# A change to a kernel

A Trainium2 kernel in raw Bass. Each change is traced through the code before it is run; then its result is given, and at the end why.

## The inputs

From the reference program:

~~~python
kernel_name = 'mk_decoder_preln_d1_seqx_r2_9cd521'
~~~

The reference program's inputs, by name, type and shape:

~~~text
x: float32 [2, 2048, 512]
ctx_1024: float32 [2, 77, 512]
mask_BxS2_ik0: int32 [2, 77]
L0_attn_Wq: float32 [1024, 512]
L0_attn_Wk: float32 [1024, 512]
L0_attn_Wv: float32 [1024, 512]
L0_attn_Wo: float32 [512, 1024]
L0_attn_rel_bias: float32 [32, 16]
L0_xattn_Wq: float32 [512, 512]
L0_xattn_bq: float32 [512]
L0_xattn_Wk: float32 [512, 512]
L0_xattn_bk: float32 [512]
L0_xattn_Wv: float32 [512, 512]
L0_xattn_bv: float32 [512]
L0_xattn_Wo: float32 [512, 512]
L0_xattn_bo: float32 [512]
L0_ffn_routing_token: float32 [512]
L0_ffn_gamma_light: float32 [512]
L0_ffn_w1_light: float32 [512, 256]
L0_ffn_b1_light: float32 [256]
L0_ffn_w2_light: float32 [256, 512]
L0_ffn_b2_light: float32 [512]
L0_ffn_gamma_heavy: float32 [512]
L0_ffn_w1_heavy: float32 [512, 2048]
L0_ffn_b1_heavy: float32 [2048]
L0_ffn_w2_heavy: float32 [2048, 512]
L0_ffn_b2_heavy: float32 [512]
~~~

## The kernel

This version passes the check below. Parts that the changes do not touch are left out, as marked.

~~~python
from contextlib import ExitStack
import concourse.bass as bass
from concourse import mybir
F32 = mybir.dt.float32
F32R = mybir.dt.float32r
I32 = mybir.dt.int32
U32 = mybir.dt.uint32
ALU = mybir.AluOpType
ACT = mybir.ActivationFunctionType
AX = mybir.AxisListType
P = 128
NB, S, D = 2, 2048, 512
H, DK = 16, 64
INNER = H * DK
KT = D // P
NT = S // P
BUCKETS, MAX_DIST = 32, 128
EPS = 1e-5
NH = NB * H
QW = 1024
QBLK = S // QW
STEPS = QBLK * NT
GROUPS = STEPS // 2
HALF_GROUPS = GROUPS // QBLK
NEAR = 3 * P
RT = 512
FAR_AFTER, FAR_BEFORE = BUCKETS // 2 - 1, BUCKETS - 1
PT_RING = 4
BLOCKS = S // 512
LOOKBACK = 2 * P
def near_columns(step):
    qb, kt = divmod(step, NT)
    first = (kt - 1) * P
    a = max(first, qb * QW, 0)
    b = min(first + NEAR, (qb + 1) * QW)
    return (a - qb * QW, b - qb * QW, a - first) if a < b else None
def segments(step):
    qb, kt = divmod(step, NT)
    near = near_columns(step)
    if near is None:
        return [(0, QW, "after" if kt * P < qb * QW else "before")]
    a, b, _ = near
    parts = [(0, a, "before"), (b, QW, "after"), (a, b, "near")]
    return [p for p in parts if p[0] < p[1]]
NEAR_STEPS = [s for s in range(STEPS) if near_columns(s)]
N_NEAR = len(NEAR_STEPS)
TERMS = [(k, i, j) for k in range(KT) for i, j in ((0, 0), (0, 1), (1, 0))]
PROJ_GROUPS = {4 * tb + 1 + i: (tb, 4 * i, 4 * i + 4) for tb in (0, 2) for i in range(3)}
PROJ_GROUPS.update({4 * tb + 2 + i: (tb, 6 * i, 6 * i + 6) for tb in (1, 3) for i in range(2)})
EVAC_GROUPS = {4 * tb + 3: tb for tb in range(BLOCKS)}
SPLIT_GROUPS = {4 * (tb + 1) % GROUPS: tb for tb in range(BLOCKS)}
FIRST_MAX, LAST_MAX = 3, 2
SUM_GROUPS = {13: 0, 5: 1}
RECIP_GROUPS = {14: 0, 6: 1}
CONTEXT_STEPS = {31: 0, 15: 1}
PART = QW // P
QUARTERS = 4
QUARTER, QP = QW // QUARTERS, P // QUARTERS
FILLS_MAX, FILLS_SCORE = 16 * 2 * BLOCKS, 16 * (3 * BLOCKS + 1)
def max_tile(g):
    if g <= LAST_MAX:
        return 0, NT - 1 - LAST_MAX + g
    return 1, g - FIRST_MAX
def attention(nc, io, scr):
    with ExitStack() as c:
        def sb(name, shape, dt=F32):
            return c.enter_context(nc.sbuf_tensor(name, shape, dt))
        def sem(name):
            return nc.alloc_semaphore(name)
# ... lines 70 to 72 left out
        QA, KA, QB, KX = range(4)
# ... lines 74 to 100 left out
        rconst = sb("rconst", [H, 4])
        x_in = c_q[:, 0:2 * D].rearrange("p (a d) -> p a d", d=D)
        xn = c_q[:, 2 * D:4 * D].rearrange("p (a d) -> p a d", d=D)
        v_out = c_k[:, :].rearrange("p (a n) -> p a n", n=INNER)
        bucket = c_d[0:BUCKETS, 0:RT]
        rtab = c_d[0:H, RT:2 * RT]
        wv_in = probs[:, :, :].rearrange("p a (b n) -> p (a b) n", n=1024)
        wv_hi = stacks[:, 1, 0:2, :].rearrange("p a (b n) -> p (a b) n", n=1024)
        wv_lo = stacks[:, 0, 0:2, :].rearrange("p a (b n) -> p (a b) n", n=1024)
        ps = c.enter_context(nc.psum_tensor("ps", [P, 8, 512], F32))
        SC, PV, PB, MX = 0, 4, 5, 6
        def proj_bank(m, tb):
            return (PB, SC + 3, SC + 2, SC + 1)[tb] if isinstance(m, int) and m == 0 else PB
        def max_bank(n, qt, pair):
            early = isinstance(n, int) and n < 0
            return (MX, SC, SC + 2)[(2 * qt + pair) % 3] if early else MX
        names = """const_ready consts_in bias_max bias_table bias_mm bias_stored wv_in wv_hi wv_lo stat
            moment rstd1 rstd2 xn turned xhi xlo vps vout w_in w_hi w_split
            proj q_hi k_own k_hi q_lo step step_hi step_lo fill_max fill_score
            maxed max_done neg_ready neg_stored neg_in
            scored biased exped summed pved summ sum_out spread recip recip_stored recip_in
            ctx_raw ctx near_tab held ctx_stored zeros lead""".split()
        s = {n: sem("a_" + n) for n in names}
        for n in ("x_in", "vstored", "v_in", "near_in", "far_in"):
            s[n] = (sem(f"a_{n}_0"), sem(f"a_{n}_1"))
        s["xn_stored"] = tuple(sem(f"a_xn_stored_{q}") for q in range(NT // 4))
        s["xn_ready"] = tuple(sem(f"a_xn_ready_{q}") for q in range(BLOCKS))
        block = c.enter_context(nc.Block())
        x_rows = io["x"].rearrange("b (t p) d -> (b t) p d", p=P)
        scr_v = scr["v"].rearrange("b h p t e -> (b h) p t e")
        scr_ctx = scr["ctx"].rearrange("b h e s -> (b h) e s")
        def past(engine, name, value):
            if not isinstance(value, int) or value > 0:
                engine.wait_ge(name, value)
        def heads(engine, head):
            head(-2, -1, 0)
            head(-1, -1, 1)
            head(0, 0, 0)
            with engine.Fori(0, NH // 2 - 2) as j:
                head(j * 2 + 1, j, 1)
                head(j * 2 + 2, j + 1, 0)
            for n in range(NH - 3, NH):
                head(n, n // 2, n % 2)
        def parts(n):
            inside = not isinstance(n, int)
            carry = inside or n > 0
            own = inside or n >= 0
            nxt = inside or -1 <= n < NH - 1
            prep = inside or n < NH - 2
            return carry, own, nxt, prep
        def has_max(n, g):
            _, own, nxt, _ = parts(n)
            return own if g <= LAST_MAX else nxt
        @block.gpsimd
        def _(pool):
# ... lines 156 to 164 left out
            pool.affine_select(out=ident[:], in_=ident[:], compare_op=ALU.not_equal, fill=1.0, base=0,
                               pattern=[[-1, P]], channel_multiplier=1).then_inc(s["const_ready"], 1)
            with pool.Fori(0, NB) as b:
                for t in range(NT):
                    g = b * NT + t
                    pool.wait_ge(s["rstd1"], g + 1)
                    pool.tensor_tensor(rstd[:, t % 2, 1:2], rstd[:, t % 2, 0:1], expo[:], ALU.pow).then_inc(s["rstd2"], 1)
            def context(n, qb):
                pool.wait_ge(s["recip_in"], 64 * n + 32 * qb + 32)
                pool.wait_ge(s["ctx_raw"], 2 * n + qb + 1)
                pool.tensor_tensor(ctx_out[:], ctx_out[:], sums[:], ALU.mult).then_inc(s["ctx"], 1)
            def head(n, k, side):
                carry, own, nxt, prep = parts(n)
                if prep:
                    pool.wait_ge(s["w_hi"], n + 3)
                    pool.tensor_tensor(w_lo[:], w_in[:], w_hi[:].bitcast(F32), ALU.subtract).then_inc(s["w_split"], 1)
                if not own:
                    return
                for st in range(STEPS):
                    qb, kt = divmod(st, NT)
                    if st in CONTEXT_STEPS:
                        of = CONTEXT_STEPS[st]
                        if of == 0 or carry:
                            context(n if of == 0 else n - 1, of)
                    if kt == 0:
                        continue
                    pool.wait_ge(s["exped"], n * STEPS + st + 1)
                    pr = probs[:, st % PT_RING, :]
                    if kt == 1:
                        past(pool, s["sum_out"], 2 * n + qb - 1)
                        pool.tensor_tensor(acc[:, qb, :], probs[:, (st - 1) % PT_RING, :], pr, ALU.add).then_inc(s["summed"], 2)
                    else:
                        pool.wait_ge(s["summed"], n * STEPS + st)
                        pool.tensor_tensor(acc[:, qb, :], acc[:, qb, :], pr, ALU.add).then_inc(s["summed"], 1)
            heads(pool, head)
            context(NH - 1, 1)
        @block.sync
        def _(sp):
            sp.dma_start(rb_in[:], io["rel_bias"]).then_inc(s["consts_in"], 16)
            sp.dma_start(bucket, io["bucket"]).then_inc(s["consts_in"], 16)
            sp.dma_start(rb_t[:], io["rel_bias_t"]).then_inc(s["consts_in"], 16)
            sp.dma_start(wv_in, io["wv"]).then_inc(s["wv_in"], 16)
            sp.dma_start(w_in[:], io["wqk"][0]).then_inc(s["w_in"], 16)
            for n in s["xn_stored"] + s["vstored"]:
                sp.sem_inc(n, 1)
            def store_rows(group):
                cols = slice(group * 512, (group + 1) * 512)
                sp.wait_ge(s["xlo"], group * 4 + 4)
                sp.dma_start(scr["xn"][0][:, :, cols], xn_hi[:, :, cols].bitcast(F32)).then_inc(s["xn_stored"][group], 16)
                sp.dma_start(scr["xn"][1][:, :, cols], xn_lo[:, :, cols].bitcast(F32)).then_inc(s["xn_stored"][group], 16)
            def norms(b, batch):
                for t in range(NT):
                    if b or t >= 2:
                        sp.wait_ge(s["xn"], b * NT + t - 1)
                    sp.dma_start(x_in[:, t % 2, :], x_rows[batch * NT + t]).then_inc(s["x_in"][t % 2], 16)
                    if b == 0 and t % 4 == 2 and t > 2:
                        store_rows(t // 4 - 1)
                    if b == 1 and t == 1:
                        store_rows(NT // 4 - 1)
            norms(0, 1)
            sp.wait_ge(s["bias_table"], 2)
            sp.dma_start(scr["rtab"], rtab).then_inc(s["bias_stored"], 16)
            sp.dma_start(scr["rconst"], rconst[:]).then_inc(s["bias_stored"], 16)
            sp.wait_ge(s["bias_stored"], 32)
            sp.dma_start(scr["near"], bass.AP(scr["rtab_h"], P - 1, [[RT, H], [-1, P], [1, NEAR]])).then_inc(s["near_tab"], 16)
            norms(1, 0)
            sp.wait_ge(s["near_tab"], 16)
            for side in range(2):
                sp.wait_ge(s["vstored"][side], NB * 16 * NT // 2 + 1)
            for q in range(BLOCKS):
                sp.sem_inc(s["xn_ready"][q], 32)
            def guard(m, side, half):
                sp.wait_ge(s["neg_ready"], 2 * m + half + 1)
                sp.sem_inc(s["held"], 1)
                past(sp, s["neg_in"], 16 * (2 * m + half))
                sp.dma_start(scr["neg"][half].rearrange("(p t) -> p t", p=P), neg_max[:, half * 8:half * 8 + 8].bitcast(F32)).then_inc(s["neg_stored"], 16)
                sp.wait_ge(s["neg_stored"], 32 * m + 16 * half + 16)
                sp.dma_start(stacks[0:1, side, QB, half * QW:(half + 1) * QW].bitcast(F32).rearrange("o (t p) -> o t p", p=P),
                             scr["neg"][half].rearrange("(o p t) -> o t p", o=1, p=P), allow_slow_non_contiguous=True).then_inc(s["neg_in"], 16)
# ... lines 244 to 271 left out
            def store_ctx(n, qb):
                sp.wait_ge(s["ctx"], 2 * n + qb + 1)
                for half in range(2):
                    q0 = qb * QW + half * 512
                    sp.dma_start(scr_ctx[n, :, q0:q0 + 512], ctx_out[64 * half:64 * half + 64, :]).then_inc(s["ctx_stored"], 16)
            def xn_block(tb, reload):
                if reload:
                    cols = slice(tb * 512, (tb + 1) * 512)
                    sp.wait_ge(s["proj"], 4 * H - BLOCKS + tb + 1)
                    sp.dma_start(xn_hi[:, :, cols].bitcast(F32), scr["xn"][0][:, :, cols]).then_inc(s["xn_ready"][tb], 16)
                    sp.dma_start(xn_lo[:, :, cols].bitcast(F32), scr["xn"][1][:, :, cols]).then_inc(s["xn_ready"][tb], 16)
                else:
                    sp.sem_inc(s["xn_ready"][tb], 32)
            def head(n, side, h_next=None, h_weights=None, reload=False):
# ... lines 286 to 292 left out
                if h_weights is not None:
                    sp.wait_ge(s["w_split"], n + 3)
                    sp.dma_start(w_in[:], io["wqk"][h_weights]).then_inc(s["w_in"], 16)
                    xn_block(0, reload)
                if own:
# ... lines 298 to 314 left out
            head(0, 0, 1, 3)
            with sp.Fori(0, H // 2 - 2) as j:
                n = j * 2 + 1
                head(n, 1, n + 1, n + 3)
# ... lines 319 to 321 left out
            head(H - 1, 1, 0, 2)
            with sp.Fori(0, H // 2 - 2) as j:
                n = j * 2 + H
                head(n, 0, j * 2 + 1, j * 2 + 3)
                head(n + 1, 1, j * 2 + 2, j * 2 + 4)
            head(NH - 4, 0, H - 3, H - 1)
            head(NH - 3, 1, H - 2)
            head(NH - 2, 0, H - 1)
            head(NH - 1, 1)
            divisors(NH - 1, 1)
            store_ctx(NH - 1, 1)
            sp.wait_ge(s["ctx_stored"], NH * QBLK * 32)
        @block.tensor
        def _(pe):
            pe.wait_ge(s["consts_in"], 48)
            pe.matmul(ps[0:H, MX, :], rb_in[:], bucket, start=True, stop=True).then_inc(s["bias_mm"], 1)
            pe.wait_ge(s["const_ready"], 1)
            w, xs = (w_hi, w_lo), (xn_hi, xn_lo)
            with pe.Fori(0, NB) as b:
                def turn(t):
                    g = b * NT + t
                    pe.wait_ge(s["xn"], g + 1)
                    if t >= 2:
                        pe.wait_ge(s["xlo"], g - 1)
                    for k in range(KT):
                        mm = pe.transpose(ps[:, t % 2, k * P:(k + 1) * P], xn[:, t % 2, k * P:(k + 1) * P], ident[:])
                    mm.then_inc(s["turned"], 1)
                def values(t):
                    g = b * NT + t
                    pe.wait_ge(s["xlo"], g + 1)
                    if t == 0:
                        pe.wait_ge(s["wv_lo"], 1)
                    for half in range(2):
                        v = 2 * t + half
                        if v >= 4:
                            pe.wait_ge(s["vout"], b * (2 * NT) + v - 3)
                        for at, (k, i, j) in enumerate(TERMS):
                            mm = pe.matmul(ps[:, 2 + v % 4, :], xs[i][:, k, t * P:(t + 1) * P],
                                           (wv_hi, wv_lo)[j][:, k, half * 512:(half + 1) * 512],
                                           start=at == 0, stop=at == len(TERMS) - 1)
                        mm.then_inc(s["vps"], 1)
                for t in range(NT + 1):
                    if t < NT:
                        turn(t)
                    if t >= 1:
                        values(t - 1)
            def project(m, tb, first, end):
                if first == 0:
                    if not (isinstance(m, int) and m == 0):
                        past(pe, s["step_lo"], 4 * m + tb)
                    if tb == 1:
                        past(pe, s["sum_out"], 2 * (m - 2))
                    if tb == 3:
# ... lines 375 to 384 left out
            def max_half(n, side, g, pair, i):
                late, qt = max_tile(g)
                m, mside = (n + 1, 1 - side) if late else (n, side)
                if i == 0:
                    if late and g == FIRST_MAX and pair == 0:
                        pe.wait_ge(s["fill_max"], FILLS_MAX * (m + 1))
                    if isinstance(n, int) and n < 0:
                        past(pe, s["max_done"], 2 * qt + pair - 2)
                    else:
                        past(pe, s["max_done"], NT * 2 * m + 2 * qt + pair)
                kc = 2 * pair + i
# ... lines 396 to 399 left out
            def score(side, st, half, kind):
                qb, kt = divmod(st, NT)
                keys = slice(kt * P, (kt + 1) * P)
                q = slice(qb * QW + half * 512, qb * QW + half * 512 + 512)
                out = ps[:, SC + 2 * (st % 2) + half, :]
                if kind == "first":
                    return pe.matmul(out, first_keys[:, side, keys], stacks[:, side, QB, q], start=True, stop=True)
                if kind == "high":
                    return pe.matmul(out, stacks[:, side, KA, keys], stacks[:, side, QA, q], start=False, stop=True, skip_group_check=True)
                return pe.matmul(out, stacks[64:128, side, KX, keys], stacks[64:128, side, QB, q], start=False, stop=True, skip_group_check=True)
            def row_tiles(n, side, g, which, own, base):
                for i in range(2):
                    if base:
                        mm = score(side, 2 * g + which, i, "low")
                    if has_max(n, g):
                        max_half(n, side, g, which, i)
                if base and which == 1:
                    mm.then_inc(s["scored"], 1)
            def value(n, k, side, st):
                qb, kt = divmod(st, NT)
                if st == 0:
                    pe.wait_ge(s["v_in"][side], k * 16 + 16)
                if kt == 0:
                    past(pe, s["ctx_raw"], 2 * n + qb)
                for half in range(2):
                    mm = pe.matmul(ps[64 * half:64 * half + 64, PV, :], v_head[:, side, kt, :],
                                   probs[:, st % PT_RING, half * 512:(half + 1) * 512],
                                   start=kt == 0, stop=kt == NT - 1)
                mm.then_inc(s["pved"], 1)
            def sum_of(n, qb, stepped):
                pe.wait_ge(s["step_lo"], stepped)
                past(pe, s["sum_out"], 2 * n + qb)
                pe.wait_ge(s["summed"], n * STEPS + NT * (qb + 1))
                for q in range(QUARTERS):
                    mm = pe.matmul(ps[QP * q:QP * q + QP, PB, 0:QUARTER], ones[:], acc[:, qb, q * QUARTER:(q + 1) * QUARTER], start=True, stop=True)
                mm.then_inc(s["summ"], 1)
            def head(n, k, side):
                carry, own, nxt, prep = parts(n)
                for g in range(GROUPS):
# ... lines 439 to 446 left out
                    for which in range(2):
# ... lines 448 to 455 left out
                        for half in range(2):
                            mm = score(side, st, half, "high")
                        if start or which == 0:
                            mm.then_inc(s["scored"], 1)
                    if prep and g in PROJ_GROUPS:
# ... lines 461 to 468 left out
                    if g in SUM_GROUPS:
                        qb = SUM_GROUPS[g]
                        of = n if qb == 0 else n - 1
                        if own if qb == 0 else carry:
                            sum_of(of, qb, 4 * (n + 2) + g // 4 if prep else 4 * NH)
            pe.wait_ge(s["vout"], NB * 2 * NT)
            heads(pe, head)
            pe.wait_ge(s["exped"], NH * STEPS)
            for st in (STEPS - 2, STEPS - 1):
                value(NH - 1, None, 1, st)
            sum_of(NH - 1, 1, 4 * NH)
        @block.scalar
        def _(act):
            act.wait_ge(s["bias_mm"], 1)
            act.wait_ge(s["bias_max"], 1)
            act.activation(rtab, ps[0:H, MX, :], ACT.Identity, bias=rconst[:, 2:3]).then_inc(s["bias_table"], 1)
            act.wait_ge(s["wv_in"], 16)
            act.copy(wv_hi, wv_in).then_inc(s["wv_hi"], 1)
            with act.Fori(0, NB) as b:
                def hi(t):
                    g = b * NT + t
                    act.wait_ge(s["turned"], g + 1)
                    if t % 4 == 0:
                        act.wait_ge(s["xn_stored"][t // 4], b * 32 + 1)
                    act.copy(xn_hi[:, :, t * P:(t + 1) * P], ps[:, t % 2, :].rearrange("p (k n) -> p k n", k=KT)).then_inc(s["xhi"], 1)
                def vout(t):
                    g = b * NT + t
                    act.wait_ge(s["vstored"][t % 2], b * (8 * NT) + 16 * (t // 2) + 1)
                    for half in range(2):
                        act.wait_ge(s["vps"], 2 * g + half + 1)
                        act.copy(v_out[:, t % 2, half * 512:(half + 1) * 512], ps[:, 2 + (2 * t + half) % 4, :]).then_inc(s["vout"], 1)
                def store(t):
                    act.wait_ge(s["vout"], (b * NT + t) * 2 + 2)
                    act.dma_start(scr["v"][1 - b, :, :, t, :].rearrange("h p e -> p h e"),
                                  v_out[:, t % 2, :].rearrange("p (h e) -> p h e", e=DK)).then_inc(s["vstored"][t % 2], 16)
                for t in range(NT + 1):
                    if t < NT:
                        hi(t)
                    if t >= 1:
                        vout(t - 1)
                        store(t - 1)
            def split_w(m):
                act.wait_ge(s["w_in"], 16 * (m + 1))
                past(act, s["proj"], 4 * m)
                act.copy(w_hi[:], w_in[:]).then_inc(s["w_hi"], 1)
            def take_out(m, tb):
                cols = slice(tb * 512, (tb + 1) * 512)
                act.wait_ge(s["proj"], 4 * m + tb + 1)
                if tb == 0:
                    past(act, s["fill_max"], FILLS_MAX * m)
                    past(act, s["fill_score"], FILLS_SCORE * m)
                act.copy(c_q[0:64, cols].bitcast(F32R), ps[0:64, proj_bank(m, tb), :]).then_inc(s["q_hi"], 1)
            def keys_out(m, tb):
                bank = proj_bank(m, tb)
                act.copy(c_d[64:128, LOOKBACK + tb * 512:LOOKBACK + (tb + 1) * 512], ps[64:128, bank, :]).then_inc(s["k_own"], 1)
                act.copy(c_k[0:64, tb * 512:(tb + 1) * 512].bitcast(F32R), ps[64:128, bank, :]).then_inc(s["k_hi"], 1)
            def step_hi(m, tb):
                act.wait_ge(s["step"], 4 * m + tb + 1)
                act.copy(c_d[0:64, LOOKBACK + tb * 512:LOOKBACK + (tb + 1) * 512].bitcast(F32R), ps[0:64, proj_bank(m, tb), :]).then_inc(s["step_hi"], 1)
            def sums_out(n, qb):
                act.wait_ge(s["summ"], 2 * n + qb + 1)
                past(act, s["ctx"], 2 * n + qb)
                act.copy(sums[:, 0:QUARTER], ps[:, PB, 0:QUARTER]).then_inc(s["sum_out"], 1)
            def values_out(n, qb):
                act.wait_ge(s["pved"], n * STEPS + NT * (qb + 1))
                past(act, s["ctx_stored"], 32 * (2 * n + qb))
                act.copy(ctx_out[:], ps[:, PV, :]).then_inc(s["ctx_raw"], 1)
            def exp(n, k, side, st):
                act.wait_ge(s["scored"], n * STEPS + st + 1)
# ... lines 538 to 544 left out
                for a, z, which in segments(st):
                    if which == "near":
                        ins = act.activation(probs[:, st % PT_RING, a:z], near_s[:, st % 2, 0:z - a], ACT.Exp)
                    else:
                        bias = {"before": far_bias[:, side, 1:2], "after": far_bias[:, side, 0:1]}[which]
                        ins = act.activation(probs[:, st % PT_RING, a:z], sc[:, a:z], ACT.Exp, bias=bias)
                ins.then_inc(s["exped"], 1)
            def first_head():
                split_w(0)
                for tb in range(BLOCKS):
                    take_out(0, tb)
                    keys_out(0, tb)
                    if tb:
                        step_hi(0, tb - 1)
                step_hi(0, BLOCKS - 1)
            def head(n, k, side):
# ... lines 561 to 564 left out
                for g in range(GROUPS):
# ... lines 566 to 584 left out
                        values_out(n, 0)
                    if g in SUM_GROUPS:
                        qb = SUM_GROUPS[g]
                        if own if qb == 0 else carry:
                            sums_out(n if qb == 0 else n - 1, qb)
            heads(act, head)
            values_out(NH - 1, 1)
            sums_out(NH - 1, 1)
        @block.vector
        def _(dve):
            dve.wait_ge(s["consts_in"], 48)
            dve.memset(rconst[:, 3:4], 0.0)
            dve.tensor_reduce(rconst[:, 2:3], rb_t[:], AX.X, ALU.max, negate=True).then_inc(s["bias_max"], 1)
            dve.wait_ge(s["bias_max"], 1)
            dve.tensor_scalar(rconst[:, 0:2], rb_t[:, FAR_AFTER:BUCKETS:BUCKETS // 2], rconst[:, 2:3], None, ALU.add).then_inc(s["bias_table"], 1)
            dve.wait_ge(s["wv_hi"], 1)
            dve.tensor_tensor(wv_lo, wv_in, wv_hi.bitcast(F32), ALU.subtract).then_inc(s["wv_lo"], 1)
            with dve.Fori(0, NB) as b:
                def stat(t):
                    g = b * NT + t
                    dve.wait_ge(s["x_in"][t % 2], b * (8 * NT) + 16 * (t // 2 + 1))
                    dve.bn_stats(stats[:, t % 2, :], x_in[:, t % 2, :]).then_inc(s["stat"], 1)
                    dve.wait_ge(s["stat"], g + 1)
                    dve.sem_inc(s["held"], 1)
                    dve.bn_aggr(moments[:, t % 2, :], stats[:, t % 2, :]).then_inc(s["moment"], 1)
                    dve.wait_ge(s["moment"], g + 1)
                    dve.tensor_scalar(rstd[:, t % 2, 0:1], moments[:, t % 2, 1:2], EPS, None, ALU.add).then_inc(s["rstd1"], 1)
                def norm(t):
                    g = b * NT + t
                    dve.wait_ge(s["rstd2"], g + 1)
                    if t >= 2:
                        dve.wait_ge(s["turned"], g - 1)
                    dve.tensor_scalar(xn[:, t % 2, :], x_in[:, t % 2, :], moments[:, t % 2, 0:1], rstd[:, t % 2, 1:2],
                                      ALU.subtract, ALU.mult).then_inc(s["xn"], 1)
                def lo(t):
                    g = b * NT + t
                    dve.wait_ge(s["xhi"], g + 1)
                    dve.tensor_tensor(xn_lo[:, :, t * P:(t + 1) * P], ps[:, t % 2, :].rearrange("p (k n) -> p k n", k=KT),
                                      xn_hi[:, :, t * P:(t + 1) * P].bitcast(F32), ALU.subtract).then_inc(s["xlo"], 1)
                stat(0)
                stat(1)
                norm(0)
                for t in range(NT):
                    if t + 1 < NT:
                        norm(t + 1)
                    if t + 2 < NT:
                        stat(t + 2)
                    lo(t)
            dve.wait_ge(s["bias_stored"], 32)
            dve.memset(c_d[64:128, 0:LOOKBACK], 0.0).then_inc(s["lead"], 1)
            dve.wait_ge(s["lead"], 1)
            def largest(n, side, g, pair):
                late, qt = max_tile(g)
                m = n + 1 if late else n
                at = NT * 2 * m + 2 * qt + pair
                dve.wait_ge(s["maxed"], at + 1)
                bank = max_bank(n, qt, pair)
                dve.tensor_reduce(maxes[:, qt, pair:pair + 1], ps[:, bank:bank + 2, :], AX.XY, ALU.max).then_inc(s["max_done"], 1)
            def guards(m, half):
                q = slice(half * 8, half * 8 + 8)
                dve.wait_ge(s["max_done"], NT * 2 * m + NT * (half + 1))
                past(dve, s["neg_stored"], 16 * (2 * m + half - 1))
                dve.tensor_reduce(neg_max[:, q], maxes[:, q, :], AX.X, ALU.max, negate=True).then_inc(s["neg_ready"], 1)
            def near(n, k, side, st):
                if st not in NEAR_STEPS:
                    return
                a, z, j0 = near_columns(st)
                dve.wait_ge(s["scored"], n * STEPS + st + 1)
                if st == 0:
                    dve.wait_ge(s["near_in"][side], k * 16 + 16)
                sc = ps[:, SC + 2 * (st % 2):SC + 2 * (st % 2) + 2, :].rearrange("p a n -> p (a n)")[:, a:z]
                dve.tensor_tensor(near_s[:, st % 2, 0:z - a], sc, near_bias[:, side, j0:j0 + z - a], ALU.add).then_inc(s["biased"], 1)
            def queries_low(m, tb):
                cols = slice(tb * 512, (tb + 1) * 512)
                dve.wait_ge(s["q_hi"], 4 * m + tb + 1)
                dve.tensor_tensor(c_q[64:128, cols].bitcast(F32R), ps[0:64, proj_bank(m, tb), :], c_q[0:64, cols], ALU.subtract).then_inc(s["q_lo"], 1)
            def step(m, tb):
                dve.wait_ge(s["k_hi"], 4 * m + tb + 1)
                dve.wait_ge(s["q_lo"], 4 * m + tb + 1)
                bank = proj_bank(m, tb)
                dve.tensor_tensor(ps[0:64, bank, :], ps[64:128, bank, :], c_d[64:128, tb * 512:(tb + 1) * 512], ALU.subtract).then_inc(s["step"], 1)
            def step_lo(m, tb):
                cols = slice(tb * 512, (tb + 1) * 512)
                dve.wait_ge(s["step_hi"], 4 * m + tb + 1)
                dve.tensor_tensor(c_k[64:128, cols].bitcast(F32R), ps[0:64, proj_bank(m, tb), :], c_d[0:64, LOOKBACK + tb * 512:LOOKBACK + (tb + 1) * 512],
                                  ALU.subtract).then_inc(s["step_lo"], 1)
            def reciprocals(n, qb):
                dve.wait_ge(s["spread"], 16 * QUARTERS * (2 * n + qb + 1))
                past(dve, s["recip_stored"], 32 * n + 16 * qb)
                dve.reciprocal(part_inv[:], part[:]).then_inc(s["recip"], 1)
            def first_head():
                for tb in range(BLOCKS):
                    queries_low(0, tb)
                    step(0, tb)
                    if tb:
                        step_lo(0, tb - 1)
                step_lo(0, BLOCKS - 1)
# ... lines 682 to 719 left out
def all_of(s):
    return [x for v in s.values() for x in (v if isinstance(v, tuple) else (v,))]
TB = 4
NTILES = NB * NT
NBLK = NTILES // TB
CD, CL, CH, CK = 512, 77, 16, 32
CM = CD // P
HPT = P // CK
LIGHT = 256
LM = LIGHT // P
MASKED = -1e20
AGES = 4
def middle(nc, io, scr):
    with ExitStack() as c:
        def sb(name, shape, dt=F32):
            return c.enter_context(nc.sbuf_tensor("m_" + name, shape, dt))
        def sem(name):
            return nc.alloc_semaphore("m_" + name)
# ... lines 738 to 771 left out
        ps = c.enter_context(nc.psum_tensor("m_ps", [P, 8, 512], F32))
# ... lines 773 to 785 left out
        LOADS_KV = [(wk2, "wk2"), (wv2, "wv2"), (bk, "bk")]
# ... lines 787 to 790 left out
        N_KV = 16 * (len(LOADS_KV) + 3)
        N_1 = 16 * (len(LOADS_1) + len(ROWS_1))
        N_2 = 16 * (len(LOADS_2) + len(ROWS_2))
        def known(count):
            return not isinstance(count, int) or count > 0
        def iterations(engine, iteration):
            for j in range(2 * TB):
                iteration(j, j % TB, lambda age, j=j: age <= j, True)
            with engine.Fori(2, NBLK - 1) as i:
                for a in range(TB):
                    iteration(i * TB + a, a, lambda age: True, True)
            for j in range(NTILES - TB, NTILES + AGES - 1):
                iteration(j, j % TB, lambda age, j=j: j - age < NTILES, j + 1 < NTILES)
        def loaded(j, a):
            return (j - a) * 8 + 16 * (a // 2 + 1)
        def stored_before(tile, a):
            return (tile - a % 2) * 8
        @block.sync
        def _(sp):
            for dst, name in LOADS_KV:
                sp.dma_start(dst[:], io[name]).then_inc(s["weights_kv"], 16)
            sp.dma_start(enc[:], io["enc"].rearrange("b p k c -> p b k c")).then_inc(s["weights_kv"], 16)
            sp.dma_start(mask_i[:], io["mask"].partition_broadcast(P)).then_inc(s["weights_kv"], 16)
            sp.dma_start(bv[:], io["bv"].partition_broadcast(CL)).then_inc(s["weights_kv"], 16)
            for t in range(2):
                sp.dma_start(ctx[:, t, :, :], scr_ctx[0, t]).then_inc(s["ctx_in"][t], 16)
                sp.dma_start(x[:, t, :], rows_in[t]).then_inc(s["x_in"][t], 16)
            for dst, name in LOADS_1:
                sp.dma_start(dst[:], io[name]).then_inc(s["weights_1"], 16)
            for dst, name in ROWS_1:
                sp.dma_start(dst[:], io[name].partition_broadcast(P)).then_inc(s["weights_1"], 16)
            for dst, name in LOADS_2:
                sp.dma_start(dst[:], io[name]).then_inc(s["weights_2"], 16)
            for dst, name in ROWS_2:
                sp.dma_start(dst[:], io[name].partition_broadcast(P)).then_inc(s["weights_2"], 16)
            def iteration(j, a, here, more):
                side, other = a % 2, 1 - a % 2
# ... lines 828 to 836 left out
                if more and (not isinstance(j, int) or j > 0):
                    sp.dma_start(x[:, (a + 1) % 4, :], rows_in[j + 1]).then_inc(s["x_in"][other], 16)
                if here(3):
                    sp.wait_ge(s["t3_lo"], j - 2)
# ... lines 841 to 852 left out
        def _(pool):
# ... lines 854 to 869 left out
            def context_lo(j, a):
                pool.wait_ge(s["ctx_hi"], j + 1)
                pool.tensor_tensor(ctx_lo[:, a % 2, :, :], ctx[:, a % 2, :, :], ctx_hi[:, a % 2, :, :].bitcast(F32), ALU.subtract).then_inc(s["ctx_lo"], 1)
            def iteration(j, a, here, more):
                if here(3):
# ... lines 875 to 1010 left out
        def _(act):
# ... lines 1012 to 1020 left out
            act.wait_ge(s["weights_1"], N_1)
            act.copy(wo_hi[:], wo[:]).then_inc(s["wo_hi"], 1)
            act.wait_ge(s["weights_2"], N_2)
            act.copy(wo2_hi[:], wo2[:]).then_inc(s["wo2_hi"], 1)
            def probs_out(j, pair):
                for m in (2 * pair, 2 * pair + 1):
                    act.wait_ge(s["tp"], (j - 2) * CM + m + 1)
                    if m == 0 and known(j - 2):
                        act.wait_ge(s["o2mm"], j - 2)
                    act.copy(pt[:, HPT * m:HPT * (m + 1), :], ps[0:CL, TP + m % 2, :].rearrange("p (k n) -> p k n", n=P)).then_inc(s["pt"], 1)
            def context_hi(j, a):
                act.wait_ge(s["ctx_in"][a % 2], (j - a) * 8 + 16 * (a // 2 + 1))
                if known(j - 1):
                    act.wait_ge(s["wo"], j - 1)
                act.copy(ctx_hi[:, a % 2, :, :], ctx[:, a % 2, :, :]).then_inc(s["ctx_hi"], 1)
            def iteration(j, a, here, more):
                if here(3):
# ... lines 1038 to 1056 left out
                if here(2):
                    act.wait_ge(s["o2mm"], j - 1)
                    if known(j - 2):
                        act.wait_ge(s["w2mm"], j - 2)
                    act.copy(o2_hi[:], ps[:, PV, :].rearrange("p (m n) -> p m n", n=P)).then_inc(s["o2_hi"], 1)
                if here(3):
                    act.wait_ge(s["rt"], j - 2)
                    if known(j - 4):
                        act.wait_ge(s["t3_stored"][1 - a % 2], 2 * stored_before(j - 3, a + 1))
                    act.copy(t3_hi[:, 1 - a % 2, :, :], ps[:, ROWS, :].rearrange("p (k n) -> p k n", n=P)).then_inc(s["t3_hi"], 1)
                if here(0):
                    act.wait_ge(s["tr1"], j + 1)
                    if known(j):
                        act.wait_ge(s["q2mm"], j)
                    act.copy(turned1[:], ps[:, TURN, :].rearrange("p (k n) -> p k n", n=P)).then_inc(s["turned1"], 1)
                if here(1):
                    act.wait_ge(s["e2"], j)
# ... lines 1074 to 1084 left out
        def _(dve):
# ... lines 1086 to 1092 left out
            dve.wait_ge(s["wo_hi"], 1)
            dve.tensor_tensor(wo_lo[:], wo[:], wo_hi[:].bitcast(F32), ALU.subtract).then_inc(s["wo_lo"], 1)
            dve.wait_ge(s["wo2_hi"], 1)
            dve.tensor_tensor(wo2_lo[:], wo2[:], wo2_hi[:].bitcast(F32), ALU.subtract).then_inc(s["wo2_lo"], 1)
            def moments(ring, side, count):
                st, mo, ep = (("st1", "mo1", "ep1"), ("st2", "mo2", "ep2"))[side]
                dve.bn_stats(stats[:, side, :], x[:, ring, :]).then_inc(s[st], 1)
                dve.wait_ge(s[st], count)
                if known(count - 1):
                    dve.wait_ge(s[("xn1", "xn3")[side]], count - 1)
                dve.sem_inc(s["held"], 1)
                dve.bn_aggr(mom[:, side, :], stats[:, side, :]).then_inc(s[mo], 1)
                dve.wait_ge(s[mo], count)
                dve.tensor_scalar(rs[:, side:side + 1], mom[:, side, 1:2], EPS, None, ALU.add).then_inc(s[ep], 1)
            def iteration(j, a, here, more):
# ... lines 1108 to 1119 left out
                if here(0):
                    dve.wait_ge(s["wo"], j + 1)
                    dve.wait_ge(s["x_in"][a % 2], loaded(j, a))
                    dve.tensor_tensor(x[:, a, :], ps[:, WO, :], x[:, a, :], ALU.add).then_inc(s["x1"], 1)
                    dve.wait_ge(s["x1"], j + 1)
# ... lines 1125 to 1137 left out
                if here(2):
                    dve.wait_ge(s["o2_hi"], j - 1)
                    if known(j - 2):
                        dve.wait_ge(s["w2mm"], j - 2)
                    dve.tensor_tensor(o2_lo[:], ps[:, PV, :].rearrange("p (m n) -> p m n", n=P), o2_hi[:].bitcast(F32), ALU.subtract).then_inc(s["o2_lo"], 1)
                if here(1):
                    dve.tensor_reduce(mx[:], et, AX.X, ALU.max).then_inc(s["mx"], 1)
                    dve.wait_ge(s["mx"], j)
                    dve.tensor_tensor(et, et, mx[:].unsqueeze(2).to_broadcast([P, CH, CL]), ALU.subtract).then_inc(s["e2"], 1)
                if here(3):
                    dve.wait_ge(s["t3_hi"], j - 2)
                    dve.tensor_tensor(t3_lo[:, out, :, :], ps[:, ROWS, :].rearrange("p (k n) -> p k n", n=P),
                                      t3_hi[:, out, :, :].bitcast(F32), ALU.subtract).then_inc(s["t3_lo"], 1)
                if here(2):
                    ring = (a + 2) % 4
# ... lines 1153 to 1166 left out
HEAVY, NUM_HEAVY = 2048, 512
HM = HEAVY // P
HT = NUM_HEAVY // P
N_ITERS, K_ROUTE, ROUTE_EPS = 50, 8.0, 0.1
LOWEST_EXP = -87.33654
LEVEL_BITS, LEVELS = 6, 5
TOKENS = 512
NCHUNK = NB * S // TOKENS
HIDDEN_TERMS = [(k, part, w) for k in range(KT) for part, w in ((0, 0), (0, 1), (1, 0))]
HIDDEN = [(ch, m, at) for ch in range(NCHUNK) for m in range(LM) for at in range(len(HIDDEN_TERMS))]
HIDDEN_FROM, HIDDEN_STEP = 3, 8
HIDDEN_TO = HIDDEN_FROM + len(HIDDEN) // HIDDEN_STEP
GELU_AFTER = HIDDEN_TO - 1
EARLY_ROWS = 4
def hidden_of(i):
    first = (i - HIDDEN_FROM) * HIDDEN_STEP
    return HIDDEN[max(first, 0):max(first + HIDDEN_STEP, 0)]
def hidden_done(i):
    last = len(HIDDEN_TERMS) - 1
    return [ch * LM + m for ch, m, at in hidden_of(i) if at == last]
def light_of(i):
    if i == GELU_AFTER:
        return list(range(EARLY_ROWS))
    tile = EARLY_ROWS + i - HIDDEN_TO
    return [tile] if i >= HIDDEN_TO else []
LIGHT_IN_LOOP = EARLY_ROWS + N_ITERS - HIDDEN_TO
def routed(nc, io, scr, out, index):
    with ExitStack() as c:
        def sb(name, shape, dt=F32):
            return c.enter_context(nc.sbuf_tensor("r_" + name, shape, dt))
        def sem(name):
            return nc.alloc_semaphore("r_" + name)
# ... lines 1199 to 1239 left out
        ps = c.enter_context(nc.psum_tensor("r_ps", [P, 8, 512], F32))
# ... lines 1241 to 1248 left out
        LOADS = [(w1, "w1h"), (gamma, "gamma_h"), (b1, "b1h"), (tokens, "tokens"), (steps, "steps"), (above, "above")]
        ROWS = [(b2, "b2h"), (places, "places")]
        N_LOADS = 16 * (len(LOADS) + len(ROWS))
        LOADS_LIGHT = [(wl1, "w1l"), (gamma_l[:], "gamma_l"), (wl2[:], "w2l"), (bl1[:], "b1l")]
        N_LIGHT = 16 * len(LOADS_LIGHT)
# ... lines 1254 to 1256 left out
        def spread(ap):
            return ap.unsqueeze(2).to_broadcast([P, NB, NT])
        @block.sync
        def _(sp):
# ... lines 1261 to 1263 left out
            for dst, name in LOADS_LIGHT:
                sp.dma_start(dst, io[name]).then_inc(s["light_in"], 16)
            def tokens_in(ch):
                for part in range(2):
                    sp.dma_start(t3[:, ch % 2, part, :, :].bitcast(F32),
                                 scr["t3"][part][:, :, ch * TOKENS:(ch + 1) * TOKENS]).then_inc(s["t3_in"][ch % 2], 16)
            def xb_in(j):
                sp.dma_start(xb[:, j % 4, :], scr_xb[j]).then_inc(s["xb_in"][j % 4], 16)
# ... lines 1272 to 1275 left out
            for dst, name in LOADS:
                sp.dma_start(dst[:], io[name]).then_inc(s["weights"], 16)
            for dst, name in ROWS:
                sp.dma_start(dst[:], io[name].partition_broadcast(P)).then_inc(s["weights"], 16)
            for ch in range(2, NCHUNK):
                sp.wait_ge(s["hidden_mm"], LM * (ch - 1))
                tokens_in(ch)
            for j in range(NTILES):
                sp.wait_ge(s["light"], j + 1)
                sp.dma_start(out_tiles[j], light[:, j % 4, :]).then_inc(s["light_stored"][j % 4], 16)
                if j + 4 < NTILES:
                    xb_in(j + 4)
            sp.dma_start(w2[:], io["w2h"]).then_inc(s["w2_in"], 16)
        @block.gpsimd
        def _(pool):
# ... lines 1291 to 1304 left out
            pool.wait_ge(s["wl1_hi"], 1)
            pool.tensor_tensor(wl1_lo[:], wl1, wl1_hi[:].bitcast(F32), ALU.subtract).then_inc(s["wl1_lo"], 1)
            for b in range(NB):
                pool.wait_ge(s["index"], b + 1)
# ... lines 1309 to 1321 left out
        def _(pe):
            pe.wait_ge(s["const"], 1)
            def hidden_mm(ch, m, at):
                q = ch * LM + m
                if at == 0:
# ... lines 1327 to 1337 left out
            def light_mm(j):
                pe.wait_ge(s["gelu_l"], LM * (j // 4 + 1))
                if j >= 4:
                    pe.wait_ge(s["light"], j - 3)
                for k in range(LM):
                    mm = pe.matmul(ps[:, 4 + j % 4, :], hidden[:, k, j * P:(j + 1) * P], wl2[:, k, :], start=k == 0, stop=k == LM - 1)
                mm.then_inc(s["light_mm"], 1)
# ... lines 1345 to 1415 left out
        def _(act):
# ... lines 1417 to 1430 left out
            act.wait_ge(s["bc"], 1)
            act.copy(rows[:], ps[:, 4:8, :].rearrange("p a n -> p (a n)")).then_inc(s["bcr"], 1)
            act.wait_ge(s["weights"], N_LOADS)
            for b in range(NB):
                for t in range(HT):
                    act.wait_ge(s["tr"], HT * b + t + 1)
                    act.copy(turned[:, :, t * P:(t + 1) * P], ps[:, t % 2, :].rearrange("p (k n) -> p k n", k=KT)).then_inc(s["trt"], 1)
                if b == 0:
                    for q in range(4):
# ... lines 1440 to 1444 left out
        def _(dve):
# ... lines 1446 to 1455 left out
            def hidden_out(q):
                dve.wait_ge(s["hidden_mm"], q + 1)
                dve.tensor_copy(hidden[:, q % LM, q // LM * TOKENS:(q // LM + 1) * TOKENS], ps[:, 1 + q % 3, :]).then_inc(s["hidden"], 1)
            def light_out(j):
                dve.wait_ge(s["light_mm"], j + 1)
                dve.wait_ge(s["xb_in"][j % 4], 16 * (j // 4 + 1))
                if j >= 4:
                    dve.wait_ge(s["light_stored"][j % 4], 16 * (j // 4))
                dve.tensor_tensor(light[:, j % 4, :], ps[:, 4 + j % 4, :], xb[:, j % 4, :], ALU.add).then_inc(s["light"], 1)
            for i in range(N_ITERS):
                dve.tensor_tensor(low[:], s_max[:], neg_a[:].unsqueeze(2).to_broadcast([P, NB, NT + 1]), ALU.min).then_inc(s["low"], 1)
                dve.wait_ge(s["low"], i + 1)
                dve.tensor_tensor(dif[:], low[:, :, 0:NT], spread(low[:, :, NT]), ALU.subtract).then_inc(s["dif"], 1)
                for q in hidden_done(i - 1):
                    hidden_out(q)
# ... lines 1471 to 1476 left out
                dve.wait_ge(s["neg_a"], i + 1)
            dve.tensor_tensor(low[:, :, 0:NT], s_max[:, :, 0:NT], spread(neg_a[:]), ALU.subtract).then_inc(s["kept"], 1)
            dve.wait_ge(s["kept"], 1)
            dve.tensor_scalar(dif[:], low[:, :, 0:NT], 0.0, None, ALU.min).then_inc(s["arg"], 1)
# ... lines 1481 to 1530 left out
            dve.wait_ge(s["r1"], 2)
            dve.tensor_tensor(place[:], run[:], tot(2), ALU.subtract).then_inc(s["r2"], 1)
            dve.wait_ge(s["r2"], 1)
            dve.tensor_tensor(run[:], place[:], tot(3), ALU.add).then_inc(s["r2"], 1)
# ... lines 1535 to 1547 left out
            dve.wait_ge(s["p1"], 1)
            dve.tensor_tensor(place[:], run[:], tot(4), ALU.subtract).then_inc(s["p1"], 1)
            dve.wait_ge(s["p1"], 2)
            dve.tensor_tensor(run[:], place[:], tot(5), ALU.add).then_inc(s["p1"], 1)
# ... lines 1552 to 1581 left out
def clear(nc, sems):
    nc.clear_and_free_semaphores(sems)
    nc.all_engine_barrier()
def program(nc, io, out):
    scr = {}
    index = [[nc.alloc_sbuf_tensor(f"index{b}{t}", [P, 1], I32) for t in range(HT)] for b in range(NB)]
    rt = nc.dram_tensor("scr_rtab", (H, RT), F32, kind="Internal")
    scr["rtab_h"] = rt
    scr["rtab"] = rt.ap()
    scr["rconst"] = nc.dram_tensor("scr_rconst", (H, 4), F32, kind="Internal").ap()
    scr["near"] = nc.dram_tensor("scr_near", (H, P, NEAR), F32, kind="Internal").ap()
    scr["v"] = nc.dram_tensor("scr_v", (NB, H, P, NT, DK), F32, kind="Internal").ap()
    scr["xn"] = nc.dram_tensor("scr_xn", (2, P, KT, S), F32, kind="Internal").ap()
    scr["ctx"] = nc.dram_tensor("scr_ctx", (NB, H, DK, S), F32, kind="Internal").ap()
    scr["inv"] = nc.dram_tensor("scr_inv", (QBLK, QW), F32, kind="Internal").ap()
    scr["neg"] = nc.dram_tensor("scr_neg", (QBLK, QW), F32, kind="Internal").ap()
    clear(nc, attention(nc, io, scr))
    scr["t3"] = nc.dram_tensor("scr_t3", (2, P, KT, NB * S), F32, kind="Internal").ap()
    scr["xb"] = nc.dram_tensor("scr_xb", (NB * S, D), F32, kind="Internal").ap()
    scr["r3"] = nc.dram_tensor("scr_r3", (NB * S, D), F32, kind="Internal").ap()
    scr["s"] = nc.dram_tensor("scr_s", (NBLK, P, TB), F32, kind="Internal").ap()
    clear(nc, middle(nc, io, scr))
    routed(nc, io, scr, out, index)
def kernel(**inputs):
# ... lines 1606 to 1640 left out
    io, feeds = {}, {}
    for name, arr in arrays.items():
        arr = np.ascontiguousarray(arr)
        feeds["in_" + name] = arr
        io[name] = nc.dram_tensor("in_" + name, arr.shape, mb.dt.from_np(arr.dtype), kind="ExternalInput").ap()
    out = nc.dram_tensor("out_0", (NB, S, D), F32, kind="ExternalOutput").ap()
# ... lines 1647 to 1649 left out
def tiles(w):
    return w.reshape(-1, P, w.shape[1]).transpose(1, 0, 2)
def columns(v):
    return v.reshape(-1, P).T
def bucket_columns():
    import numpy as np
    rp = 255 - np.arange(RT)
    half = BUCKETS // 2
    exact = half // 2
    n = np.abs(rp)
    large = exact + (np.log(np.maximum(n, 1).astype(np.float32) / np.float32(exact))
                     / np.float32(np.log(MAX_DIST / exact)) * np.float32(half - exact)).astype(np.int32)
    b = (rp > 0) * half + np.where(n < exact, n, np.minimum(large, half - 1))
    return (np.arange(BUCKETS)[:, None] == b[None, :]).astype(np.float32)
~~~

## The check

Each version is built for the chip and then run in the instruction-level simulator with its race detector on. The run must end, and the outputs must be finite and agree with the reference within bounds. A version can fail by a data race, a semaphore race, a deadlock, NaN or inf, wrong values, a read of memory that it has not written, or a refusal by the build. The simulator fills memory that was never written with NaN and refuses most reads of bytes that still belong to an earlier tile.

## Change 1, to the kernel above

~~~diff
--- before.py
+++ after.py
@@ -203,7 +203,10 @@
             sp.dma_start(rb_in[:], io["rel_bias"]).then_inc(s["consts_in"], 16)
             sp.dma_start(bucket, io["bucket"]).then_inc(s["consts_in"], 16)
             sp.dma_start(rb_t[:], io["rel_bias_t"]).then_inc(s["consts_in"], 16)
-            sp.dma_start(wv_in, io["wv"]).then_inc(s["wv_in"], 16)
+            for t in range(2):
+                sp.dma_start(x_in[:, t, :], x_rows[NT + t]).then_inc(s["x_in"][t], 16)
+            for k in range(KT):
+                sp.dma_start(wv_in[:, k, :], io["wv"][:, k, :]).then_inc(s["wv_in"], 16)
             sp.dma_start(w_in[:], io["wqk"][0]).then_inc(s["w_in"], 16)
             for n in s["xn_stored"] + s["vstored"]:
                 sp.sem_inc(n, 1)
@@ -213,9 +216,8 @@
                 sp.dma_start(scr["xn"][0][:, :, cols], xn_hi[:, :, cols].bitcast(F32)).then_inc(s["xn_stored"][group], 16)
                 sp.dma_start(scr["xn"][1][:, :, cols], xn_lo[:, :, cols].bitcast(F32)).then_inc(s["xn_stored"][group], 16)
             def norms(b, batch):
-                for t in range(NT):
-                    if b or t >= 2:
-                        sp.wait_ge(s["xn"], b * NT + t - 1)
+                for t in range(0 if b else 2, NT):
+                    sp.wait_ge(s["xn"], b * NT + t - 1)
                     sp.dma_start(x_in[:, t % 2, :], x_rows[batch * NT + t]).then_inc(s["x_in"][t % 2], 16)
                     if b == 0 and t % 4 == 2 and t > 2:
                         store_rows(t // 4 - 1)
@@ -337,7 +339,7 @@
             pe.matmul(ps[0:H, MX, :], rb_in[:], bucket, start=True, stop=True).then_inc(s["bias_mm"], 1)
             pe.wait_ge(s["const_ready"], 1)
             w, xs = (w_hi, w_lo), (xn_hi, xn_lo)
-            with pe.Fori(0, NB) as b:
+            for b in range(NB):
                 def turn(t):
                     g = b * NT + t
                     pe.wait_ge(s["xn"], g + 1)
@@ -349,13 +351,13 @@
                 def values(t):
                     g = b * NT + t
                     pe.wait_ge(s["xlo"], g + 1)
-                    if t == 0:
-                        pe.wait_ge(s["wv_lo"], 1)
                     for half in range(2):
                         v = 2 * t + half
                         if v >= 4:
                             pe.wait_ge(s["vout"], b * (2 * NT) + v - 3)
                         for at, (k, i, j) in enumerate(TERMS):
+                            if v == 0 and at % 3 == 0:
+                                pe.wait_ge(s["wv_lo"], k + 1)
                             mm = pe.matmul(ps[:, 2 + v % 4, :], xs[i][:, k, t * P:(t + 1) * P],
                                            (wv_hi, wv_lo)[j][:, k, half * 512:(half + 1) * 512],
                                            start=at == 0, stop=at == len(TERMS) - 1)
@@ -482,9 +484,7 @@
             act.wait_ge(s["bias_mm"], 1)
             act.wait_ge(s["bias_max"], 1)
             act.activation(rtab, ps[0:H, MX, :], ACT.Identity, bias=rconst[:, 2:3]).then_inc(s["bias_table"], 1)
-            act.wait_ge(s["wv_in"], 16)
-            act.copy(wv_hi, wv_in).then_inc(s["wv_hi"], 1)
-            with act.Fori(0, NB) as b:
+            for b in range(NB):
                 def hi(t):
                     g = b * NT + t
                     act.wait_ge(s["turned"], g + 1)
@@ -504,6 +504,10 @@
                 for t in range(NT + 1):
                     if t < NT:
                         hi(t)
+                    if b == 0 and t == 0:
+                        for k in range(KT):
+                            act.wait_ge(s["wv_in"], 16 * (k + 1))
+                            act.copy(wv_hi[:, k, :], wv_in[:, k, :]).then_inc(s["wv_hi"], 1)
                     if t >= 1:
                         vout(t - 1)
                         store(t - 1)
@@ -597,9 +601,7 @@
             dve.tensor_reduce(rconst[:, 2:3], rb_t[:], AX.X, ALU.max, negate=True).then_inc(s["bias_max"], 1)
             dve.wait_ge(s["bias_max"], 1)
             dve.tensor_scalar(rconst[:, 0:2], rb_t[:, FAR_AFTER:BUCKETS:BUCKETS // 2], rconst[:, 2:3], None, ALU.add).then_inc(s["bias_table"], 1)
-            dve.wait_ge(s["wv_hi"], 1)
-            dve.tensor_tensor(wv_lo, wv_in, wv_hi.bitcast(F32), ALU.subtract).then_inc(s["wv_lo"], 1)
-            with dve.Fori(0, NB) as b:
+            for b in range(NB):
                 def stat(t):
                     g = b * NT + t
                     dve.wait_ge(s["x_in"][t % 2], b * (8 * NT) + 16 * (t // 2 + 1))
@@ -627,9 +629,15 @@
                 for t in range(NT):
                     if t + 1 < NT:
                         norm(t + 1)
+                    if b == 0 and t == 0:
+                        lo(t)
+                        for k in range(KT):
+                            dve.wait_ge(s["wv_hi"], k + 1)
+                            dve.tensor_tensor(wv_lo[:, k, :], wv_in[:, k, :], wv_hi[:, k, :].bitcast(F32), ALU.subtract).then_inc(s["wv_lo"], 1)
                     if t + 2 < NT:
                         stat(t + 2)
-                    lo(t)
+                    if b or t:
+                        lo(t)
             dve.wait_ge(s["bias_stored"], 32)
             dve.memset(c_d[64:128, 0:LOOKBACK], 0.0).then_inc(s["lead"], 1)
             dve.wait_ge(s["lead"], 1)
~~~

### Trace

1. Hunks in order.
 - SP prologue: two x_in loads (tiles 0 and 1 of batch 1) move ahead of the weights. The single wv load becomes KT=4 loads of `wv_in[:, k, :]`, all on `wv_in`.
 - `norms`: starts at t=2 for b=0 and waits on `xn` every trip.
 - PE: Fori becomes a Python loop; the `wv_lo` wait becomes k+1, before each k's first term of v=0.
 - ACT: Fori becomes a Python loop; the whole-tensor wv_hi copy becomes four slices after hi(0), each with `act.wait_ge(s["wv_in"], 16 * (k + 1))`.
 - DVE: Fori becomes a Python loop; the wv_lo subtraction becomes four slices after the early `lo(0)`, and later `lo(t)` is under `if b or t`.

2. Slice shapes. `wv_in` is probs rearranged with n=1024, and QW=1024 with PT_RING=4, so it is [128, 4, 1024]. `wv_hi` and `wv_lo` are stacks[:, side, 0:2, :] with S=2048, so (a b)=4 and n=1024. Slice k is [128, 1024] on all sides, and the four slices cover exactly what the single load covered. `io["wv"][:, k, :]` has the matching form. All operands lie in SBUF or DRAM, so nothing here is illegal for DMA, ACT or DVE.

3. Hoisted x_in loads. Does the count still fit `b * (8 * NT) + 16 * (t // 2 + 1)`? Tile 0 gives side 0 its 16, tile 1 gives side 1 its 16. For b=0, t=2 waits xn >= 1 (norm(0) has read slot 0), then brings side 0 to 32, which stat(2) waits for. t=15 waits xn >= 14 and brings side 1 to 128. For b=1, t=0 waits xn >= 15 and brings side 0 to 144 = 128+16. The source is `x_rows[NT + t]`, the same as norms(0, 1) with batch 1. Only one load per side is outstanding, since slot reuse follows the norm that consumed the previous load. The counts hold.

4. store_rows positions. For b=0 it is called at t=6, 10, 14 with groups 0, 1, 2; for b=1 at t=1 with group 3. Starting at t=2 skips none of these, because t>2 was already demanded. The list of stores is unchanged.

5. Is there a deadlock at the start? ACT: hi(0) needs turned 1, which needs PE turn(0), which needs xn 1 from norm(0), with rstd2 from Pool. ACT then copies the four wv slices as loads arrive; no engine's progress is needed for those loads. DVE: norm(1) needs rstd2 2; lo(0) needs xhi 1 from hi(0); then wv_hi 1..4 from ACT. PE: turn(0), turn(1), then values(0), which needs xlo 1 and wv_lo 1..4. DVE supplies these before stat(2). Then stat(2) needs side 0 at 32, which SP gives after xn 1. There is no cycle.

6. Middle and last trips. At t=5, b=0, DVE runs norm(6), stat(7), lo(5), as before. With b=1 the `if b or t` arm runs at t=0 too, so lo is executed once per tile: 16+16 = 32 increments of xlo. PE's turn(t) with t>=2 waits xlo >= g-1; for b=1, t=0 banks 0 and 1 are not waited for directly, but PE's values(15) of b=0 already waited xlo >= 16. That covers both banks.

7. The unrolled closures. `b` in stat, hi, turn is read when called inside the same trip, so 0 and 1 are the values seen. Pool's own Fori still produces 32 rstd2 increments. Wait values such as `b * (2 * NT) + v - 3` become constants with the same numbers. Nothing fails here.

8. PE's wv_lo waits. For v=0, at=0,3,6,9 have k=0..3, so the waits are 1,2,3,4. The first term of k needs wv_hi[k], the second needs wv_lo[k]. wv_lo k+1 comes from a DVE instruction that itself waited wv_hi k+1, all producers being one in-order engine. By half=1 the wait for 4 has passed. Counts from ACT and DVE each have one producer, so these waits are exact.

9. Now the `wv_in` waits. Producer lines: `for k in range(KT): sp.dma_start(wv_in[:, k, :], ...).then_inc(s["wv_in"], 16)`. Nothing stands between the four issues, so four DMAs are in flight on one semaphore. Consumer: for k=0 the wait is >= 16, k=1 >= 32, k=2 >= 48, k=3 >= 64. Does >= 16 mean slice 0 has landed? Each DMA covers 128 partitions and is split over up to 16 DMA engines, each of which adds 1 as its own share lands. The Trainium skill's page on DMA states that when two DMAs in flight share one semaphore, a wait for 16·(k+1) can pass before DMA k has fully landed, because a later DMA's early engine completions fill the count.
 With numbers: engines 0 to 3 may finish their share of all four DMAs, which gives 4·4 = 16, while engines 4 to 15 have landed nothing. The wait for 16 passes, and `act.copy(wv_hi[:, 0, :], wv_in[:, 0, :])` would read partitions whose bytes have not arrived.

10. Could another order close that? hi(0) comes before the copy on ACT, and depends on x_in side 0, the constants, and norm(0). The x_in loads were issued before the wv loads, on the same queue; their completion says nothing of later loads. consts_in 48 covers three earlier DMAs. The same skill page says completion is not FIFO per issuing engine. Only the k=3 wait, 64, is a full total and safe. DVE's read of wv_in[:, k] is ordered after ACT's copy only, so it inherits the same gap for k=0..2.

11. How the same code handles other DMAs: consts_in is waited at 48 of three loads, bias_stored at 32 of two stores, and x_in has one semaphore per slot. The old wv wait was 16 for one load. The new waits at 16, 32 and 48 are intermediate totals over a group with no order inside it, so increments of different DMAs can meet them.

12. Weighing. Shapes, counts, closures and start-up dependencies hold. The one fault is the partial wait on `wv_in` with four DMAs outstanding. It is met first at ACT's k=0 copy: a wait that different increments can satisfy. The unordered read of wv_in follows from it, but the ambiguity of the semaphore itself is the primary fault. The forecast is that the race detector reports a semaphore race there; the remaining chance is that the simulator treats the loads of one queue as completing in order.

Verdict before the run: it fails with a semaphore race (chance of passing: 14 in 100).

### Result

The version failed with a semaphore race.

~~~text
SemaphoreRace: Activation (I-6027) waits for semaphore $106 a_wv_in >= 16, which can be met by SP (I-904) (incremented it to 16) and also by SP (I-907) (incremented it to 64): on hardware the wait may pass after either.
~~~

## Trying a fix

Step 9 found it: Activation's `a_wv_in >= 16` is ACT's k=0 wait; SP I-904 and I-907, which bring it to 16 and 64, are likely the first and last slice loads. Each slice needs its own semaphore, which keeps all four in flight; no other printed wait slips so.

~~~diff
--- before.py
+++ after.py
@@ -115,5 +115,5 @@
             early = isinstance(n, int) and n < 0
             return (MX, SC, SC + 2)[(2 * qt + pair) % 3] if early else MX
-        names = """const_ready consts_in bias_max bias_table bias_mm bias_stored wv_in wv_hi wv_lo stat
+        names = """const_ready consts_in bias_max bias_table bias_mm bias_stored wv_hi wv_lo stat
             moment rstd1 rstd2 xn turned xhi xlo vps vout w_in w_hi w_split
             proj q_hi k_own k_hi q_lo step step_hi step_lo fill_max fill_score
@@ -126,4 +126,5 @@
         s["xn_stored"] = tuple(sem(f"a_xn_stored_{q}") for q in range(NT // 4))
         s["xn_ready"] = tuple(sem(f"a_xn_ready_{q}") for q in range(BLOCKS))
+        s["wv_in"] = tuple(sem(f"a_wv_in_{k}") for k in range(KT))
         block = c.enter_context(nc.Block())
         x_rows = io["x"].rearrange("b (t p) d -> (b t) p d", p=P)
@@ -207,5 +208,5 @@
                 sp.dma_start(x_in[:, t, :], x_rows[NT + t]).then_inc(s["x_in"][t], 16)
             for k in range(KT):
-                sp.dma_start(wv_in[:, k, :], io["wv"][:, k, :]).then_inc(s["wv_in"], 16)
+                sp.dma_start(wv_in[:, k, :], io["wv"][:, k, :]).then_inc(s["wv_in"][k], 16)
             sp.dma_start(w_in[:], io["wqk"][0]).then_inc(s["w_in"], 16)
             for n in s["xn_stored"] + s["vstored"]:
@@ -507,5 +508,5 @@
                     if b == 0 and t == 0:
                         for k in range(KT):
-                            act.wait_ge(s["wv_in"], 16 * (k + 1))
+                            act.wait_ge(s["wv_in"][k], 16)
                             act.copy(wv_hi[:, k, :], wv_in[:, k, :]).then_inc(s["wv_hi"], 1)
                     if t >= 1:
~~~

Each `wv_in` semaphore now has one DMA and one wait for its full 16, so no other load can fill the count. DVE inherits the order through `wv_hi`. Three more semaphores are allocated, and `all_of` flattens tuples. The remaining risk is a left-out use of the old semaphore, or a fault hidden in the unrolled loops; the recount of `x_in`, `xlo` and `vout` shows none. Chance of passing: 88 in 100.

The patched version passed the check.

The pass bears out the cause; the patched version was not run on a chip. The patch cures the fault: all four `wv` loads stay in flight, and each ACT copy waits for the full 16 of its own slice. It adds no order between the loads, gives up no part of the change, and costs three more semaphores. The pass also shows that no left-out line needed the old `wv_in` semaphore.

## Why change 1 failed

A wait for a count of DMA increments is exact only if every increment it does not count is ordered after the wait or after the increments it does count. The Trainium skill's DMA page gives the reason and reports stale data seen on trn2, so on a chip this copy could read stale data too; this kernel was not run on one. Before the change, one load met one wait for its full 16.

The trace in hindsight. Step 9 decided the case, and it holds: four loads with nothing between their issues, one semaphore, and a partial wait. Its example does give 4·4 = 16. Step 10 rightly found no other order, and step 11's recounts agree with the code. Step 2 took `[128, 4, 1024]` from constants and indexing, since the allocations of `probs` and `stacks` are left out; nothing in the fault depends on that. The result settles step 12's remaining doubt: the checker does not accept issue order on SP's queue as completion order. The patched version's pass supports steps 3 to 8 on the hoisted loads and the unrolled loops, which the first fault could have hidden.

To carry over. When one load is split into several DMAs so that a consumer can start on early pieces, check that no wait takes an intermediate total of a semaphore shared by DMAs in flight; each piece waited for alone needs its own semaphore, or the wait must be for the full total, or the increments that it does not count must be ordered after the wait or after those that it counts.
